# A change to a kernel

A Trainium2 kernel in raw Bass. Each change is traced through the code before it is run; then its result is given, and at the end why.

## The inputs

From the reference program:

~~~python
kernel_name = 'mk_flamingo_gated_d2_seqx_r4_0b75fa'
~~~

The reference program's inputs, by name, type and shape:

~~~text
x: float32 [2, 1024, 256]
ctx_1024: float32 [2, 77, 256]
mask_BxSxS2_bk1: bool [2, 1024, 77]
mask_BxS2_bk1: bool [2, 77]
g_xattn: float32 [2]
g_ffn: float32 [2]
L0_xattn_wq: float32 [16, 256, 64]
L0_xattn_bq: float32 [16, 64]
L0_xattn_wk: float32 [16, 256, 64]
L0_xattn_bk: float32 [16, 64]
L0_xattn_wv: float32 [16, 256, 64]
L0_xattn_bv: float32 [16, 64]
L0_xattn_wo: float32 [1024, 256]
L0_xattn_bo: float32 [256]
L0_ffn_cn_w1: float32 [256, 256]
L0_ffn_cn_b1: float32 [256]
L0_ffn_cn_w2: float32 [256, 128]
L0_ffn_cn_b2: float32 [128]
L0_ffn_cn_w3: float32 [128, 64]
L0_ffn_cn_b3: float32 [64]
L0_ffn_cn_w4: float32 [64, 1]
L0_ffn_cn_b4: float32 [1]
L0_ffn_gc_w1: float32 [256, 128]
L0_ffn_gc_b1: float32 [128]
L0_ffn_gc_w2: float32 [128, 64]
L0_ffn_gc_b2: float32 [64]
L0_ffn_gc_w3: float32 [64, 1]
L0_ffn_gc_b3: float32 [1]
L0_ffn_adaptive_range: float32 [1]
L1_xattn_Wq: float32 [256, 256]
L1_xattn_Wk: float32 [256, 256]
L1_xattn_Wv: float32 [256, 256]
L1_xattn_Wo: float32 [256, 256]
L1_ffn_w_router: float32 [256, 8]
L1_ffn_w1: float32 [8, 256, 512]
L1_ffn_w3: float32 [8, 256, 512]
L1_ffn_w2: float32 [8, 512, 256]
L1_ffn_ws1: float32 [256, 512]
L1_ffn_ws3: float32 [256, 512]
L1_ffn_ws2: float32 [512, 256]
~~~

## The kernel

This version passes the check below. Parts that the changes do not touch are left out, as marked.

~~~python
from contextlib import ExitStack
import concourse.bass as bass
from concourse import mybir
P = 128
B, S, D = 2, 1024, 256
T = B * S // P
TB = T // B
KD = D // P
NK = 77
H = 16
DK = 64
HD = D // H
PAIRS = H // 2
PW = 2 * NK
# ... lines 15 to 28 left out
G4 = 512
NG = B * S // G4
NE = 8
# ... lines 32 to 65 left out
    last = min(c * P + P, HK) - 1
    return c * P // NK, last // NK - c * P // NK + 1
class Chain:
# ... lines 69 to 79 left out
    def enter(self, turn, each):
        self.at = self.n + (self.base if isinstance(self.base, int) else 0)
        self.base, self.n, self.each = self.at + turn * each, 0, each
    def leave(self, turns):
        assert self.n == self.each, (self.n, self.each)
        self.base, self.n = self.at + turns * self.each, 0
# ... lines 86 to 92 left out
def build(nc, x, ctxT, maskT, mask1, consts, small, wk0, wv0, wq0T, wo0, bo0, cw1, cw2, cw3, cw4,
          gw1, gw2, gw3, wq1, wk1, wv1, wo1, wr, w1, w3, w2, ws1, ws3, ws2, out, dbg=None):
    st = ExitStack()
    with st:
        def sb(name, cols, dt=F32, rows=P):
            return st.enter_context(nc.sbuf_tensor(name, [rows] + (cols if isinstance(cols, list) else [cols]), dt))
        def sem(name):
            return st.enter_context(nc.semaphore(name))
        ps = st.enter_context(nc.psum_tensor("ps", [P, 8, 512], F32))
        xs = sb("x_rows", [T, D])
        con = sb("consts_sb", C_N)
        par = sb("params_sb", V_N)
        ctx = sb("ctx_sb", [KD, B * NK])
        early = sb("early", 2 * NE * KD * F)
        middle = sb("middle", NE * FC * D + T * RW)
        work = sb("work", 7392)
        late = sb("late", 7168)
        mrow_u8 = sb("mask_row_u8", [B, NK], mybir.dt.uint8, 1)
        mrf = sb("mask_row_f", [B, NK], rows=1); mval = sb("mask_valid", [4], rows=1)
        masks = sb("masks", 4 * HK // 2 + B * S // 2 + B * S // 4)
        stats = sb("stats", [T, 6]); mv = sb("mean_var", [T, 2])
        vare = sb("var_eps", T); rstd = sb("rstd", T); mhalf = sb("minus_half", T)
        mx = sb("maxes", H); den = sb("den", H); rden = sb("rden", H)
        gate = sb("gates", 4); gw = sb("gate_work", 8)
        ones_bf = sb("ones_bf", P, BF16)
        up_bf = sb("upper_bf", P, BF16)
        gcx = sb("gc_x", [KD, B]); gh1 = sb("gc_h1", B); gh2 = sb("gc_h2", B, rows=64); gtan = sb("gc_tanh", B)
        cpl = sb("coupling", 4); hb = sb("half_biases", 2)
        def cut(region, at, shape):
            n = 1
            for s in shape:
                n *= s
            v = region[:, at:at + n]
            if len(shape) == 1:
                return v
            names = "abcd"[:len(shape)]
            return v.rearrange(f"p ({' '.join(names)}) -> p {' '.join(names)}", **dict(zip(names[1:], shape[1:])))
# ... lines 130 to 134 left out
        warm = cut(work, 0, [2 * P])
# ... lines 136 to 147 left out
        st_x = cut(early, 0, [KD, NG, G4])
        xng = cut(early, 4096, [NG, 4, D])
        h1 = [cut(early, 8192 + 1024 * p, [2, G4]) for p in range(2)]
        h2 = [cut(early, 10240 + 512 * p, [G4]) for p in range(2)]
        h3 = [cut(early, 11264 + 512 * p, [G4]) for p in range(2)]
        tt = [cut(early, 12288 + 512 * p, [G4]) for p in range(2)]
        cs = cut(early, 13312, [G4]); u0 = cut(early, 13824, [G4]); u1 = cut(early, 14336, [G4])
# ... lines 155 to 157 left out
        xn = [cut(work, 256 * p, [D]) for p in range(2)]
        xnT = [cut(work, 512 + 256 * p, [KD, P]) for p in range(2)]
        qT = [cut(work, 1024 + 256 * p, [KD, P]) for p in range(2)]
        xa = cut(work, 512, [2 * KD, P])
        sc = [cut(work, 1536 + HK * p, [HK]) for p in range(2)]
        pt = [cut(work, 4000 + KC * P * p, [KC, P]) for p in range(2)]
        att = cut(work, 6560, [D])
# ... lines 165 to 173 left out
        csum = cut(late, B * 2 * PW, [KD, NG])
# ... lines 175 to 178 left out
        odd = cut(late, B * 2 * PW + KD * NG, [2])
        nets = lw + 2048
        fw1 = cut(late, nets, [KD, 256]); fw2 = cut(late, nets + 512, [KD, P]); fw3 = cut(late, nets + 768, [64])
        fw4 = late[:, nets + 832:nets + 960]
        cb3 = late[:, nets + 1408:nets + 1410]
        gwt1 = cut(late, nets + 960, [KD, P]); gwt2 = cut(late, nets + 1216, [64])
        gwt3 = late[0:64, nets + 1280:nets + 1408]
        sw13 = cut(late, 0, [2, KD, F]); sw2 = cut(late, 2048, [FC, D]); xTs = cut(late, 3072, [NG, KD, G4])
        xT = [xTs[:, (o + 2) % NG, :, :] for o in range(NG)]
        sil_s = [cut(work, 3600 + 512 * p, [G4]) for p in range(4)]
        hs = [cut(work, 512, [FC, G4]), cut(masks, 1600, [FC, G4])]
        xg2 = [cut(work, 2560 + RW * p, [RW]) for p in range(4)]
        xgT2 = [cut(work, 5648 + 512 * p, [2, KD, P]) for p in range(2)]
        xg = xg2[2:4]
        xgT = [xgT2[1][:, p, :, :] for p in range(2)]
        wb = [cut(late, 3072 * p, [2, KD, F]) for p in range(2)]
        sil2 = [cut(work, 3600 + 256 * f, [2 * P]) for f in range(FC)]
        hT2 = [cut(work, 4624 * p, [FC, 2 * P]) for p in range(2)]
        sil = [cut(work, 3600 + 512 * p, [F]) for p in range(2)]
        hh = [cut(work, 4624 + 512 * p, [F]) for p in range(2)]
# ... lines 199 to 205 stand in the diff
        cmpq = cut(masks, 1280, [NE, 2]); cnt = cut(masks, 1312, [2, NE]); under = cut(masks, 1328, [2, NE, NE])
        first = cut(masks, 1456, [2, NE]); thr = cut(masks, 1472, [2, NE])
        rem, lim, far = [cut(masks, 1488 + NE * n, [NE]) for n in range(3)]
        scn = cut(masks, 1512, [2, SLOTS]); full_n = cut(masks, 1592, [1])
        scmp = cut(masks, 0, [2, SLOTS, NE]); sdif = cut(masks, 2 * SLOTS * NE, [SLOTS])
        oh = [oh0, oh1]
        m1 = sb("top1", T); m2 = sb("top2", T); r1 = sb("route_r", T)
        esum = sb("route_sum", T); ersum = sb("route_rsum", T)
        wt = [sb(f"route_w{k}", T) for k in range(2)]
        msk = sb("route_mask", [T, NE], BF16)
        sexp = sb("slot_expert_1", SLOTS)
        sei = sb("slot_expert", SLOTS, I32)
        idx = [sb(f"row_index{k}", T, U32) for k in range(2)]
        spare = work[:, 7392 - RW:7392]
        slot_meta = sb("slot_tokens", [SLOTS, 2])
        turn = sb("turn", 1)
        to = [sb(f"out_index{k}", 1, U32) for k in range(2)]
        rows_in = nc.dram_tensor("expert_rows", (SLOTS * P, RW), F32, kind="Internal").ap()
        names = """ld_x0 ld_x ld_par ld_con vo_fill ld_ctx ld_k0 ld_k1 ld_q ld_q2 ld_v0 ld_v1 ld_o ld_mask ld_bo warm_done ld_ffn ld_l1 ld_w13 ld_w2 ld_sh ld_sh2
        dve_seq act_seq pool_seq var_done rstd_done memset_done gate_done
        su_mm su_kv su_wsum su_shift su_w su_w2 su_pa su_pb su_ea su_ed su_turn su_ta su_td bo_done ones_done su1_mm su1_dve va_fill ld_va mask_done mrow_done
# ... lines 227 to 233 stand in the diff
            return i + k // 2 + (k % 2) * TB
        def ffn_group(n):
            return n // 2 % 2 + 2 * (n % 2)
        block = st.enter_context(nc.Block())
        @block.sync
        def _(sp):
            sp.dma_start(ctx[:], ctxT).then_inc(q["ld_ctx"], 16)
            def weights(dst, src, n, name):
                a, z = 4 * P * n, 4 * P * n + 4 * P
                sp.dma_start(dst[:, :, a:z], src[:, a:z].rearrange("(k p) n -> p k n", p=P)).then_inc(q[name], 16)
            def tiles(a, z, name):
                for b in range(B):
                    t = TB * b
                    sp.dma_start(xs[:, t + a:t + z, :],
                                 x[P * (t + a):P * (t + z), :].rearrange("(t p) d -> p t d", p=P)).then_inc(q[name], 16)
            wq_rows = wq0T.rearrange("(j p) n -> p j n", p=P)
            weights(wk_s, wk0, 0, "ld_k0")
            weights(wk_s, wk0, 1, "ld_k1")
            sp.dma_start(wq_s[:, 0:4, :], wq_rows[:, 0:4, :]).then_inc(q["ld_q"], 16)
            weights(wv_s, wv0, 0, "ld_v0")
            tiles(0, 2, "ld_x0")
# ... lines 255 to 261 stand in the diff
            for dst, src in ((wv1s, wv1), (wo1s, wo1)):
                sp.dma_start(dst, src.rearrange("(k p) n -> p k n", p=P)).then_inc(q["ld_l1"], 16)
            for dst, src in ((wk1s, wk1), (wq1s, wq1)):
                for k in range(KD):
                    for m in range(2):
                        sp.dma_start(dst[:, k, P * m:P * m + P].rearrange("p (r e) -> p r e", r=4),
                                     src[P * k:P * k + P, :].rearrange("p (r m e) -> p r m e", r=4, m=2)[:, :, m, :]
                                     ).then_inc(q["ld_l1"], 16)
            for dst, src in ((fw1[:], cw1.rearrange("(k p) n -> p k n", p=P)),
# ... lines 271 to 277 stand in the diff
                sp.dma_start(rows_in[s * P:(s + 1) * P, :], spare).then_inc(q["r_zero"], 16)
            sp.dma_start(out[T * P:(T + 1) * P, :], spare[:, 0:D]).then_inc(q["st_out"], 16)
            sp.wait_ge(q["n_pv"], T)
            for e in range(NE):
                sp.dma_start(w2s[:, e, :, :], w2[e].rearrange("(f p) d -> p f d", p=P)).then_inc(q["ld_w2"], 16)
            sp.wait_ge(q["su1_dve"], 2)
            for h in range(H):
                for c in range(NK * h // P, (NK * h + NK - 1) // P + 1):
                    a, z = max(NK * h, P * c), min(NK * h + NK, P * c + P)
                    sp.dma_start(va[a - P * c:z - P * c, :, c, h - heads_of(c)[0], 0:HD],
                                 vtok[a - NK * h:z - NK * h, :, HD * h:HD * h + HD]).then_inc(q["ld_va"], 16)
            sp.wait_ge(q["f_bt"], T // 2)
            sp.wait_ge(q["ld_va"], 16 * (H + KC - 1))
            for e in range(NE):
                sp.dma_start(w13[:, e, 0, :, :], w1[e].rearrange("(k p) n -> p k n", p=P)).then_inc(q["ld_w13"], 16)
                sp.dma_start(w13[:, e, 1, :, :], w3[e].rearrange("(k p) n -> p k n", p=P)).then_inc(q["ld_w13"], 16)
            sp.wait_ge(q["a_sc"], 4 * T)
            sp.dma_start(sw13[:, 0, :, :], ws1.rearrange("(k p) n -> p k n", p=P)).then_inc(q["ld_sh"], 16)
            sp.dma_start(sw13[:, 1, :, :], ws3.rearrange("(k p) n -> p k n", p=P)).then_inc(q["ld_sh"], 16)
            sp.wait_ge(q["a_pv"], T)
            sp.dma_start(sw2, ws2.rearrange("(f p) d -> p f d", p=P)).then_inc(q["ld_sh2"], 16)
# ... lines 299 to 303 left out
            for o in range(NG - 2):
                store(o)
            sp.wait_ge(q["r_scat0"], T * 16)
            sp.wait_ge(q["r_scat1"], T * 16)
# ... lines 308 to 322 left out
            def load_weights(i, k):
                j = 2 * i + k
                e = sp.value_load(sei[0:1, bass.ds(2 * j, 1)], min_val=0, max_val=NE - 1)
                for w, src in enumerate((w1, w3)):
                    sp.dma_start(wb[k][:, w, :, :], src[bass.ds(e, 1), :, :].rearrange("a (k p) n -> p (a k) n", p=P)
# ... lines 328 to 331 left out
            sp.wait_ge(q["s_h"], 2 * FC * NG)
            load_weights(0, 0)
            load_weights(0, 1)
            store(NG - 2)
            store(NG - 1)
# ... lines 337 to 350 left out
        def _(pool):
# ... lines 352 to 388 left out
            pool.wait_ge(q["r_zero"], 16 * SLOTS)
            pool.wait_ge(q["r_row"], 1)
            for k in range(2):
                pool.wait_ge(q["r_pos"], k + 1)
# ... lines 393 to 405 left out
            pool.wait_ge(q["st_out"], 16 * (NG + 1))
# ... lines 407 to 414 left out
        def _(pe):
            def mm(o, l, r, start=True, stop=True, **kw):
                return nc.tensor.matmul(o, l, r, start=start, stop=stop, **kw)
            def tr(o, i, rows=P):
                return nc.tensor.transpose(o, i, ident[0:rows, 0:rows])
            pe.wait_ge(q["warm_done"], 1)
            for n in range(4):
                mm(ps[:, 7, 0:2 * P], warm[:, 0:P], warm)
            def project(w, n):
                for j in range(4 * n, 4 * n + 4):
                    u = j // 3
                    o = ps[:, 3 * w + u, PW * (j - 3 * u):PW * (j - 3 * u) + PW]
                    for k in range(KD):
                        last = mm(o, (wk_s, wv_s)[w][:, k, P * j:P * j + P], ctx[:, k, :], k == 0, k == KD - 1)
# ... lines 429 to 439 left out
            for t in range(T):
                last = mm(ps[:, (6, 7, 0)[t // 6], NK * (t % 6):NK * (t % 6) + NK],
# ... lines 442 to 446 left out
            def unit(n):
# ... lines 448 to 452 left out
                for j in range(j0, j1):
                    for r in range(2):
                        rows = slice(64 * r, 64 * r + 64)
                        last = mm(ps[:, UNIT_BANKS[n][r], PW * (j - j0):PW * (j - j0) + PW],
# ... lines 457 to 476 left out
            def turn_out(g):
# ... lines 478 to 485 left out
                for c in (c0, c0 + 1):
                    w = min(P, HK - P * c)
                    for m in range(KD):
                        last = tr(turned(g)[0:w, c - c0, P * m:P * m + P], voT[:, b, m, P * c:P * c + w])
                last.then_inc(q["su_turn"], 1)
            def su1(w):
                pe.wait_ge(q["ld_l1"], 160)
                pe.wait_ge(q["f_a4"], 2 * w + 3)
                if w == 0:
                    for m in range(2):
                        for k in range(KD):
                            last = mm(ps[:, 7, PW * m:PW * m + PW], wk1s[:, k, P * m:P * m + P], ctx[:, k, :],
                                      k == 0, k == KD - 1)
                else:
                    for b in range(B):
                        for k in range(KD):
                            last = mm(ps[0:NK, 7, D * b:D * b + D], ctx[:, k, NK * b:NK * b + NK], wv1s[:, k, :],
                                      k == 0, k == KD - 1)
                last.then_inc(q["su1_mm"], 1)
            def xt0(i, k):
# ... lines 506 to 508 left out
                for m in range(KD):
                    last = tr(ps[:, 5, P * m:P * m + P], xn[k % 2][:, P * m:P * m + P])
                last.then_inc(q["n_tx"], 1)
            def trans_p(i, k, pre, ready, groups=(0, 1, 2)):
# ... lines 513 to 515 left out
                for j in groups:
                    c0, c1 = PTG[j]
                    after(pe, q[pre + "_pt"], 3 * t + j - 1)
                    for c in range(c0, c1):
                        w = min(P, HK - P * c)
                        last = tr(ps[0:w, first + (k + j) % 2, P * (c - c0):P * (c - c0) + P],
                                  sc[k % 2][:, P * c:P * c + w])
                    last.then_inc(q[pre + "_tp"], 1)
            def scores0(i, k, seeded=True):
# ... lines 525 to 527 left out
                for u, (a, z) in enumerate(UNITS):
# ... lines 529 to 531 left out
                    else:
                        mm(ps[:, u, 0:n], mlhs[:, p, 0:P], spread(id_bf, 1, [NK, z - a, NK]), True, True)
                    for m in range(KD):
                        last = mm(ps[:, u, 0:n], xnT[p][:, m, :], gk[:, p, m, NK * a:NK * z], False, m == KD - 1,
                                  skip_group_check=True)
                    last.then_inc(q["n_sc"], 1)
            def pv0(i, k, groups=(0, 1, 2)):
# ... lines 539 to 542 left out
                for j in groups:
                    pe.wait_ge(q["n_pt"], 3 * t + j + 1)
                    for c in range(*PTG[j]):
                        last = mm(ps[:, 6 + p, 0:D], pt[p][:, c, :], vo[:, p, c, :], c == 0, c == KC - 1)
# ... lines 547 to 582 left out
            def to_columns(n, banks):
                g = ffn_group(n)
                pe.wait_ge(q["f_xn"], 4 * n + 4)
                for m in range(KD):
                    for j in range(4):
                        last = tr(ps[:, banks[m], P * j:P * j + P], xng[:, g, j, P * m:P * m + P])
                    last.then_inc(q["f_tx"], 1)
            def net1(n, o):
                g = ffn_group(n)
                pe.wait_ge(q["f_upd"], n + 1)
                for m in range(KD):
                    last = mm(ps[:, 4 * (n % 2) + o, :], fw1[:, m, P * o:P * o + P], st_x[:, m, g, :],
                              m == 0, m == KD - 1)
                last.then_inc(q["f_l1"], 1)
            def net2(n):
                pe.wait_ge(q["f_a1"], 2 * n + 2)
                for m in range(KD):
                    last = mm(ps[:, 4 * (n % 2) + 2, :], fw2[:, m, :], h1[n % 2][:, m, :], m == 0, m == KD - 1)
                last.then_inc(q["f_l2"], 1)
            def net3(p):
                pe.wait_ge(q["f_a2"], 2 * p + 2)
                after(pe, q["f_a4"], 2 * p)
                mm(ps[0:64, 3, :], fw3[:], h2[0])
                mm(ps[64:P, 3, :], fw3[:], h2[1]).then_inc(q["f_l3"], 1)
            def net4(p):
# ... lines 608 to 610 left out
                for k in range(2):
                    rows = slice(64 * k, 64 * k + 64)
                    mm(ps[:, 7 - 4 * k, :], fw4[rows], h3[p % 2][rows, :]).then_inc(q["f_l4"], 1)
            def to_rows(n, u, bank):
                g = ffn_group(n)
                pe.wait_ge(q["f_upd"], 2 * NG + n + 5)
                for j in range(2):
                    for m in range(KD):
                        at = P * (2 * u + j)
                        last = tr(ps[:, bank, D * j + P * m:D * j + P * m + P], st_x[:, m, g, at:at + P])
# ... lines 621 to 640 left out
            def pooled(l, r, o, n):
                pe.wait_ge(q["f_gact"] if n else q["f_gcx"], n if n else 1)
                for m in range(len(l)):
                    last = mm(o, l[m], r[m], m == 0, m == len(l) - 1)
# ... lines 645 to 673 left out
            def keep_warm(n, bank):
                for _ in range(n):
                    mm(ps[:, bank, :], fw1[:, 0, 0:P], fw1[:].rearrange("p k n -> p (k n)"))
            keep_warm(2, 1)
            def columns1(i, k, x=True, a=True):
# ... lines 679 to 682 left out
                if x:
                    pe.wait_ge(q["a_xn"], n + 1)
                    for m in range(KD):
                        last = tr(ps[:, 7, P * m:P * m + P], xn[k % 2][:, P * m:P * m + P])
                if a:
                    pe.wait_ge(q["a_att"], n - 2)
                    for m in range(KD):
                        last = tr(ps[:, 7, D + P * m:D + P * m + P], att[:, P * m:P * m + P])
                last.then_inc(q["a_tx"], 1)
            def queries(i, k, x=True, a=True):
                n = 2 * i + k
                pe.wait_ge(q["a_xt"], n + 1)
                if x:
                    for o in range(2):
                        for m in range(KD):
                            last = mm(ps[:, 7, P * o:P * o + P], wq1s[:, m, P * o:P * o + P], xa[:, m, :],
                                      m == 0, m == KD - 1)
                if a:
                    for m in range(KD):
                        last = mm(ps[:, 7, D:2 * D], xa[:, KD + m, :], wo1s[:, m, :], m == 0, m == KD - 1)
                last.then_inc(q["a_qm"], 1)
            def scores1(i, k, seeded=True):
# ... lines 705 to 707 left out
                for m in range(2):
                    for r in range(4):
# ... lines 710 to 712 left out
                        last = mm(ps[:, r, PW * m:PW * m + PW], qT[p][rows, m, :], kb1[rows, p, m, :],
# ... lines 714 to 716 left out
            def pv1(i, k):
# ... lines 718 to 720 left out
                for c in range(KC):
# ... lines 722 to 724 left out
                    last = mm(ps[:, 6, 17 * h0:17 * (h0 + n)], pt[p][:, c, :], va[:, p, c, 0:n, :],
# ... lines 726 to 740 left out
            for b in range(B):
                last = mm(ps[:, 4, NK * b:NK * b + NK], ones_bf[0:1, :], mrow[b])
# ... lines 743 to 746 left out
            for r in range(4):
                last = mm(ps[:, r, 0:4 * NK], ones_bf[0:1, :], spread(mrow[0], 1, [1, 4, NK]))
# ... lines 749 to 769 left out
                columns1(0, n + 1)
                if n > 2:
                    pe.wait_ge(q["f_res"], n + 2)
                trans_p(0, n - 1, "a", "_exp", (0, 1))
                queries(0, n + 1)
                trans_p(0, n - 1, "a", "_exp", (2,))
                pe.wait_ge(q["a_pt"], 3 * (n - 1) + 2)
                to_rows(n // 2 + 1, n % 2, 4 + n % 2)
                pv1(0, n - 1)
            pe.wait_ge(q["f_res"], 8)
            with pe.Fori(3, TB - 1) as i:
                step1(i, 0)
                step1(i, 1)
            step1(TB - 1, 0)
            step1(TB - 1, 1, nxt=False)
            def router_xt(o, bank):
                pe.wait_ge(q["r_xn"], 4 * o + 4)
                for m in range(KD):
# ... lines 788 to 801 stand in the diff
            pv1(TB - 1, 1)
            pe.wait_ge(q["a_sub"], 4 * T)
            router_xt(0, 0)
            pe.wait_ge(q["a_pt"], 3 * T)
# ... lines 806 to 813 stand in the diff
                for w in range(2):
                    for m in range(KD):
                        last = mm(ps[:, 2 * (n % 3) + w, :], sw13[:, w, m, P * f:P * f + P],
                                  xT[o][:, m, :], m == 0, m == KD - 1)
                    last.then_inc(q["s_h"], 1)
            def s_down(o, u):
                pe.wait_ge(q["s_hs"], 4 * o + 4)
                after(pe, q["s_res"], 2 * o + u - 1)
                for j in range(2):
                    for f in range(FC):
                        at = P * (2 * u + j)
                        last = mm(ps[:, 6 + u, D * j:D * j + D], hs[o % 2][:, f, at:at + P], sw2[:, f, :],
                                  f == 0, f == FC - 1)
                last.then_inc(q["s_y"], 1)
            pe.wait_ge(q["ld_sh"], 32)
            s_up(0, 0)
# ... lines 830 to 843 stand in the diff
            for t in range(1, T + 1):
# ... lines 845 to 857 stand in the diff
            s_down(1, 1)
            s_up(2, 2)
            s_up(2, 3)
            s_up(3, 0)
            s_down(2, 0)
            for f in range(1, FC):
                s_up(3, f)
            s_down(2, 1)
            def expert_of(s):
                return pe.value_load(sei[0:1, bass.ds(s, 1)], min_val=0, max_val=NE - 1)
            def d_trans(i, k):
                j = 2 * i + k
                pe.wait_ge(q[f"d_ld{k % 2}"], 32 * (i + k // 2 + 1))
                after(pe, q["d_xt"], j)
                for u in range(2):
                    for m in range(KD):
                        at = D * u + P * m
                        last = tr(ps[:, 4, at:at + P], xg2[2 * (k % 2) + u][:, P * m:P * m + P])
                last.then_inc(q["d_tx"], 1)
            def d_up(i, k, lagging=None):
# ... lines 878 to 880 left out
                for f in range(FC):
                    after(pe, q["d_hh"], 4 * j - 3 + f)
                    for w in range(2):
                        for m in range(KD):
                            last = mm(ps[:, f, 2 * P * w:2 * P * w + 2 * P],
# ... lines 886 to 891 left out
            def d_down(i, k, e=None):
# ... lines 893 to 897 left out
                for u in range(2):
                    for f in range(FC):
                        last = mm(ps[:, 7 - u, 0:D], hT2[k % 2][:, f, P * u:P * u + P],
# ... lines 901 to 907 left out
            def e_trans(i, k):
# ... lines 909 to 913 left out
                for m in range(KD):
                    last = tr(ps[:, 4, P * m:P * m + P], xg[k % 2][:, P * m:P * m + P])
                last.then_inc(q["e_tx"], 1)
            def e_up(i, k, lagging=None):
# ... lines 918 to 925 left out
                for w in range(2):
                    for m in range(KD):
                        last = mm(ps[:, 2 * p + w, :], xgT[p][:, m, :],
# ... lines 929 to 933 left out
            def e_hidden_t(i, k):
# ... lines 935 to 940 left out
                for u in range(2):
                    for f in range(2):
                        last = tr(ps[:, 5 + u, P * f:P * f + P], hh[k % 2][:, P * (2 * u + f):P * (2 * u + f) + P])
                    last.then_inc(q["e_th"], 1)
            def e_down(i, k, e=None):
# ... lines 946 to 951 left out
                for f in range(FC):
                    last = mm(ps[:, 7, 0:D], hT[k % 2][:, f, :],
# ... lines 954 to 961 left out
            pe.wait_ge(q["s_hs"], 4 * NG - 1)
            d_trans(0, 0)
            s_down(NG - 1, 0)
            s_down(NG - 1, 1)
# ... lines 966 to 992 left out
        def _(act):
            def copy(o, i):
                return nc.scalar.activation(o, i, ACT.Copy)
# ... lines 996 to 1007 left out
            for n in range(3):
                act.wait_ge(q["n_seed_mm"], n + 1)
                t0, t1 = 6 * n, min(6 * n + 6, T)
                copy(seed0[:, t0:t1, :].rearrange("p t k -> p (t k)"),
# ... lines 1012 to 1014 left out
            def even_rows(n):
                act.wait_ge(q["su_pa"], n + 1)
                copy(heads_rows(n, 0), unit_bank(n, 0)).then_inc(q["su_ea"], 1)
# ... lines 1018 to 1035 left out
            def ev_pt(i, k, pre, groups=(0, 1, 2)):
                t = 2 * i + k
                after(act, q[pre + "_pv"], t - 1)
                for j in groups:
                    c0, c1 = PTG[j]
                    act.wait_ge(q[pre + "_tp"], 3 * t + j + 1)
                    bank = ps[:, (3 if pre == "n" else 4) + (k + j) % 2, :]
                    if c1 < KC:
                        last = copy(pt[k % 2][:, c0:c1, :].rearrange("p c t -> p (c t)"), bank[:, 0:P * (c1 - c0)])
                    else:
                        copy(pt[k % 2][:, c0, :], bank[:, 0:P])
                        last = copy(pt[k % 2][0:LASTK, c0 + 1, :], bank[0:LASTK, P:2 * P])
# ... lines 1048 to 1053 left out
            def seeds0(i, k, units):
                t = 2 * i + k
                if units[0] == 0:
                    act.wait_ge(q["n_seeds"], 3)
                    copy(pick[:, k % 2, :], seed0[:, bass.ds(tile_of(i, k), 1), :].rearrange("p a n -> p (a n)")
                         ).then_inc(q["n_pick"], 1)
                    act.wait_ge(q["n_pick"], t)
                for u in units:
                    a, z = UNITS[u]
                    act.wait_ge(q["n_sub"], 3 * t - 2 + u)
                    copy(ps[:, u, 0:NK * (z - a)].rearrange("p (h t) -> p h t", t=NK),
# ... lines 1065 to 1171 left out
            def ev_columns(i, k, x=True, a=True):
# ... lines 1173 to 1176 left out
                copy(xa[:, c0:c1, :].rearrange("p k t -> p (k t)"), ps[:, 7, P * c0:P * c1]).then_inc(q["a_xt"], 1)
            def ev_q(i, k):
# ... lines 1179 to 1181 left out
                copy(qT[k % 2].rearrange("p k t -> p (k t)"), ps[:, 7, 0:D]).then_inc(q["a_q"], 1)
            def seeds(i, k, bands):
                t = 2 * i + k
                for u in bands:
                    a, z = BANDS[u]
                    act.wait_ge(q["a_sub"], 4 * t - 3 + u)
                    copy(ps[:, u, 0:NK * (z - a)].rearrange("p (h t) -> p h t", t=NK),
# ... lines 1189 to 1207 left out
            copy(seed.rearrange("p b t -> p (b t)"), ps[:, 4, 0:B * NK]).then_inc(q["seed_row"], 1)
# ... lines 1209 to 1216 left out
                step1(i, 0)
                step1(i, 1)
            step1(TB - 1, 0)
            step1(TB - 1, 1, nxt=False)
            ev_columns(TB - 1, 3, x=False)
            ev_pt(TB - 1, 1, "a")
            def ev_router(o, bank):
                for m in range(KD):
                    act.wait_ge(q["r_tx"], 2 * o + m + 1)
                    copy(xT[o][:, m, :], ps[:, bank + m, :]).then_inc(q["r_ev"], 1)
            ev_router(0, 0)
            ev_columns(TB - 1, 4, x=False)
            ev_router(1, 2)
            def s_silu(o, f):
                n = 4 * o + f
                act.wait_ge(q["s_h"], 2 * n + 1)
                after(act, q["s_hs"], n - 3)
                nc.scalar.activation(sil_s[n % 4], ps[:, 2 * (n % 3), :], ACT.Silu).then_inc(q["s_sil"], 1)
# ... lines 1235 to 1246 stand in the diff
                j = 2 * i + k
                act.wait_ge(q["d_tx"], j + 1)
                after(act, q["d_h"], 4 * j - 4)
                copy(xgT2[k % 2].rearrange("p u k t -> p (u k t)"), ps[:, 4, :]).then_inc(q["d_xt"], 1)
            def d_silu(i, k):
                j = 2 * i + k
                for f in range(FC):
                    act.wait_ge(q["d_h"], 4 * j + f + 1)
                    after(act, q["d_hh"], 4 * j - 3 + f)
                    nc.scalar.activation(sil2[f], ps[:, f, 0:2 * P], ACT.Silu).then_inc(q["d_sil"], 1)
            def e_xt(i, k):
                s = 2 * i + k
                act.wait_ge(q["e_tx"], s + 1)
                if isinstance(s, int) and s < 2:
                    act.wait_ge(q["d_h"], 4 * DOUBLES - 4)
                else:
                    act.wait_ge(q["e_h"], 2 * (s - 1))
                copy(xgT[k % 2].rearrange("p k t -> p (k t)"), ps[:, 4, 0:D]).then_inc(q["e_xt"], 1)
            def e_ht(i, k):
# ... lines 1266 to 1270 left out
                copy(hT[k % 2][:, 0:2, :].rearrange("p f t -> p (f t)"), ps[:, 5, 0:2 * P]).then_inc(q["e_hTa"], 1)
# ... lines 1272 to 1307 left out
        @block.vector
        def _(dve):
            v = nc.vector
            seq = Chain(dve, q["dve_seq"])
            def norm_stats(tile):
                seq.mark(v.bn_stats(stats[:, tile, :], xs[:, tile, :]))
            def norm(o, tile):
                return v.tensor_scalar(o, xs[:, tile, :], mv[:, tile, 0:1], rstd[:, tile:tile + 1]
                                       if isinstance(tile, int) else rstd[:, bass.ds(tile, 1)],
                                       ALU.subtract, ALU.mult)
            def variances(n):
                a, z = NORMS[n]
                seq.sync()
                for b in range(B):
                    for t in range(TB * b + 2 * a, TB * b + 2 * z):
                        seq.mark(v.bn_aggr(mv[:, t, :], stats[:, t, :]))
                seq.sync()
                v.tensor_scalar(quarters(vare[:])[:, :, a:z, :], quarters(mv[:, :, 1])[:, :, a:z, :], EPS, None,
# ... lines 1326 to 1331 stand in the diff
            for p in range(2):
                seq.mark(v.memset(pt[p][:, KC - 1, :], 0.0))
            seq.sync()
            for p in range(2):
                seq.mark(v.memset(pt[p][BO_ROW:BO_ROW + 1, KC - 1, :], 1.0))
            dve.wait_ge(q["ld_par"], 16)
            seq.mark(v.tensor_scalar(hb[:, 0:1], par[:, V_GB3:V_GB3 + 1], 0.5, None, ALU.mult))
            seq.mark(v.tensor_scalar(hb[:, 1:2], par[:, V_CB4:V_CB4 + 1], 0.5, None, ALU.mult))
            def keys_values(w, u):
                j0, j1 = 3 * u, min(3 * u + 3, PAIRS)
                col, o = ((V_BK, ks), (V_BV, vs))[w]
                dve.wait_ge(q["su_mm"], 3 * w + u + 1)
                v.tensor_tensor(o[:, j0:j1, :], ps[:, 3 * w + u, 0:PW * (j1 - j0)].rearrange("p (j n) -> p j n", n=PW),
                                spread(par[:, col + j0:col + j1], 2, [P, j1 - j0, PW]), ALU.add).then_inc(q["su_kv"], 1)
            def shifts(j0):
                seq(v.tensor_tensor(shift[:, j0:j0 + 4], par[:, V_BQ + j0:V_BQ + j0 + 4], wsum[:, j0:j0 + 4], ALU.subtract))
                v.tensor_scalar(shift[:, j0:j0 + 4], shift[:, j0:j0 + 4], 1.0 / D, None, ALU.mult
                                ).then_inc(q["su_shift"], 1)
# ... lines 1350 to 1395 left out
            def su1_build(w):
                dve.wait_ge(q["su1_mm"], w + 1)
                if w == 0:
                    src = ps[:, 7, 0:2 * PW].rearrange("p (m b t) -> p m b t", m=2, b=B)
                    for b in range(B):
                        for m in range(2):
                            last = v.tensor_tensor(kb1[:, b, m, :].rearrange("p (h t) -> p h t", h=2),
                                                   spread(src[:, m, b, :], 1, [P, 2, NK]), spread(odd, 2, [P, 2, NK]), ALU.mult)
# ... lines 1404 to 1406 left out
            def soft(i, k, pre):
                t = 2 * i + k
                after(dve, q[pre + "_tp"], 3 * t - 3)
                if pre == "n":
                    for u, (a, z) in enumerate(UNITS):
                        dve.wait_ge(q["n_sc"], 3 * t + u + 1)
                        n = z - a
                        src = ps[:, u, 0:NK * n].rearrange("p (h t) -> p h t", h=n)
                        seq(v.tensor_reduce(mx[:, a:z], src, AX.X, ALU.max))
                        v.tensor_tensor(sc[k % 2][:, NK * a:NK * z].rearrange("p (h t) -> p h t", h=n), src,
                                        spread(mx[:, a:z], 2, [P, n, NK]), ALU.subtract).then_inc(q["n_sub"], 1)
                else:
                    for u in (0, 2):
                        dve.wait_ge(q["a_sc"], 4 * t + u + 2)
                        src = ps[:, u:u + 2, 0:4 * NK].rearrange("p c (h t) -> p c h t", h=4)
                        top = mx[:, 4 * u:4 * u + 8].rearrange("p (c h) -> p c h", c=2)
                        seq(v.tensor_reduce(top, src, AX.X, ALU.max))
                        o = sc[k % 2][:, 4 * NK * u:4 * NK * (u + 2)].rearrange("p (c h t) -> p c h t", c=2, h=4)
                        v.tensor_tensor(o, src, spread(top, 3, [P, 2, 4, NK]), ALU.subtract).then_inc(q["a_sub"], 2)
# ... lines 1426 to 1504 left out
            dve.wait_ge(q["f_upd"], NG)
# ... lines 1506 to 1526 left out
            def ffn_out(n, u, bank, turn):
# ... lines 1528 to 1530 left out
                v.scalar_tensor_tensor(xx, ps[:, bank, :], gate[:, 2:3], xx, ALU.mult,
# ... lines 1532 to 1594 left out
            dve.wait_ge(q["rstd_done"], 8)
            xn0(3, 2, "a")
            norm_stats(tile_of(3, -2))
            step1(3, 1)
            with dve.Fori(4, TB - 1) as i:
                seq.enter(i - 4, 8)
                step1(i, 0)
                step1(i, 1)
            seq.leave(TB - 5)
            tiles_of = [[t + j for t in GROUPS[2 * n:2 * n + 2] for j in range(4)] for n in range(2)]
            step1(TB - 1, 0, nxt=False)
            variances(8)
            step1(TB - 1, 1, nxt=False, last=True)
            att1(TB - 1, 0)
            normed(9, tiles_of[0], lambda t: xn4[:, t, :], "r_xn")
            res1(TB - 1, 0, last=True)
            norm_stats(tile_of(TB - 1, 0))
            att1(TB - 1, 1)
# ... lines 1613 to 1624 stand in the diff
                dve.wait_ge(q["s_sil"], n + 1)
                after(dve, q["s_y"], 2 * o - 2)
                v.tensor_tensor(hs[o % 2][:, f, :], sil_s[n % 4], ps[:, 2 * (n % 3) + 1, :],
                                ALU.mult).then_inc(q["s_hs"], 1)
            def s_out(o, u):
                dve.wait_ge(q["s_y"], 2 * o + u + 1)
                t = GROUPS[o] + 2 * u
                xx = xs[:, t:t + 2, :].rearrange("p t d -> p (t d)")
                v.scalar_tensor_tensor(xx, ps[:, 6 + u, :], gw[:, 0:1], xx, ALU.mult, ALU.add).then_inc(q["s_res"], 1)
                dve.wait_ge(q["s_res"], 2 * o + u + 1)
            full = [P, T, NE]
            rev = spread(con[:, C_RE:C_RE + NE], 1, full)
            def one_hot(o, scores, top):
                seq(v.tensor_reduce(top[:], scores[:], AX.X, ALU.max))
                seq(v.tensor_tensor(ra[:], scores[:], spread(top[:], 2, full), ALU.is_equal))
                seq(v.tensor_tensor(ra[:], ra[:], rev, ALU.mult))
                seq(v.tensor_reduce(r1[:], ra[:], AX.X, ALU.max))
                seq(v.tensor_tensor(o[:], ra[:], spread(r1[:], 2, full), ALU.is_equal))
            flat = "p t e -> p (t e)"
            def slots():
                dve.wait_ge(q["r_rank"], 1)
# ... lines 1646 to 1675 left out
                for k in range(2):
                    v.tensor_copy(idx[k][:], (m1, m2)[k][:]).then_inc(q["r_pos"], 1)
# ... lines 1678 to 1680 left out
                                    ALU.is_le))
                seq(v.tensor_reduce(scn[:], scmp[:], AX.X, ALU.add))
                seq(v.tensor_tensor(sdif[:], scn[:, 1, :], scn[:, 0, :], ALU.subtract))
                seq(v.scalar_tensor_tensor(sdif[:], scn[:, 1, :], 0.0, sdif[:], ALU.is_gt, ALU.mult))
                seq(v.tensor_tensor(sexp[:], scn[:, 0, :], sdif[:], ALU.add))
                v.tensor_scalar(sei[:], sexp[:], -1.0, None, ALU.add).then_inc(q["r_exp"], 1)
                dve.wait_ge(q["r_exp"], 1)
            def route_weights():
                dve.wait_ge(q["r_e"], 1)
                seq.mark(v.tensor_reduce(esum[:], esc[:], AX.X, ALU.add))
                for k in range(2):
                    seq.mark(v.tensor_tensor((ra, lg2)[k][:], esc[:], oh[k][:], ALU.mult))
                seq.sync()
                seq.mark(v.reciprocal(ersum[:], esum[:]))
                for k in range(2):
                    seq.mark(v.tensor_reduce(wt[k][:], (ra, lg2)[k][:], AX.X, ALU.add))
                seq.sync()
                seq.mark(v.scalar_tensor_tensor(trow[:, :, D + 1], wt[1][:], gw[:, 1:2], ersum[:], ALU.mult, ALU.mult))
# ... lines 1699 to 1712 stand in the diff
            seq.mark(v.tensor_copy(trow[:, :, D], con[:, C_TK:C_TK + T]))
            seq(v.scalar_tensor_tensor(lg2[:].rearrange(flat), oh[0][:].rearrange(flat), -BIG,
# ... lines 1715 to 1730 stand in the diff
            s_out(1, 1)
            s_prod(2, 2)
            s_prod(2, 3)
            s_prod(3, 0)
            s_out(2, 0)
            for f in range(1, FC):
                s_prod(3, f)
            s_out(2, 1)
            s_out(3, 0)
            s_out(3, 1)
            def meta_of(s, rows, ready, each=1):
                meta = slot_meta[:, bass.ds(s, 1), :].rearrange("p a n -> p (a n)")
                v.scalar_tensor_tensor(meta[:, 1:2], rows[:, D + 3:D + 4], sexp[:, bass.ds(s, 1)],
                                       rows[:, D + 2:D + 3], ALU.is_equal, ALU.mult).then_inc(q["e_pick"], 1)
                v.tensor_copy(meta[:, 0:1], rows[:, D:D + 1])
                dve.wait_ge(q["e_pick"], s + 1)
                v.tensor_tensor(meta[:, 1:2], meta[:, 1:2], rows[:, D + 1:D + 2], ALU.add).then_inc(q[ready], each)
            def weighted(s, k, ready, count, rows):
# ... lines 1749 to 1822 left out
def kernel(**inputs):
# ... lines 1824 to 1856 left out
    arrays = {
# ... lines 1858 to 1869 left out
        "wr": a["L1_ffn_w_router"], "w1": a["L1_ffn_w1"], "w3": a["L1_ffn_w3"], "w2": a["L1_ffn_w2"],
# ... lines 1871 to 1882 left out
~~~

## The check

Each version is built for the chip and then run in the instruction-level simulator with its race detector on. The run must end, and the outputs must be finite and agree with the reference within bounds. A version can fail by a data race, a semaphore race, a deadlock, NaN or inf, wrong values, a read of memory that it has not written, or a refusal by the build. The simulator fills memory that was never written with NaN and refuses most reads of bytes that still belong to an earlier tile. The race detector takes semaphore waits and drains, with what follows from them, as order. Queue order serves between TensorE's matmuls and transposes, except in the row-tile case below; on another engine it does not order a compute instruction's write after an earlier compute instruction's read, whatever the distance. It also counts as data races, when nothing orders them, two engines on one PSUM bank and 32-partition quadrant, reads included; two matmuls from different row tiles of one tiling mode into one bank and quadrant; and two Pool instructions in which different Q7 cores both read or both write the same 16 partitions, the cores being counted from each operand's start partition. A wait on an engine's compute instruction covers its earlier compute instructions. Most reads of SBUF or PSUM bytes last written under another tensor's name are refused, padding included.

## Change 1, to the kernel above

~~~diff
--- before.py
+++ after.py
@@ -199,7 +199,8 @@
         hT = [cut(work, 512 * p, [FC, P]) for p in range(2)]
         yo = [cut(work, 1024 + 256 * p, [D]) for p in range(2)]
         seed = cut(masks, 3700, [B, NK])
-        wrs = sb("w_router", [KD, NE])
+        wrs = sb("w_router", [KD, 32])
+        lgT = cut(work, 6816, [G4])
         lg, lg2, ra, oh0, oh1, esc, rank = [cut(masks, T * NE * n, [T, NE]) for n in range(7)]
         below = cut(masks, T * NE * 7, [NE, NE])
         cmp_ = cut(masks, T * NE * 9, [NE, T // 2])
@@ -227,7 +228,7 @@
         seed_mm seed_row n_seed_mm n_seeds n_pick n_seed n_xn n_tx n_xt n_sc n_sub n_exp n_p n_tp n_pt n_pv n_res
         f_xn f_tx f_ev f_gcx f_gmm f_gact f_cpl f_l1 f_l2 f_l3 f_l4 f_a1 f_a2 f_a3 f_tanh f_a4 f_prod f_sum f_upd f_bt f_res
         a_mask a_seed a_xn a_tx a_xt a_qm a_q a_sc a_sub a_exp a_tp a_pt a_pv a_att a_res
-        r_xn r_tx r_ev r_lg r_lgc r_e r_esc r_mask r_rank r_pos r_zero r_row r_scat0 r_scat1
+        r_xn r_tx r_ev r_lg r_lgT r_lgx r_lgc r_e r_esc r_mask r_rank r_pos r_zero r_row r_scat0 r_scat1
         s_h s_sil s_hs s_y s_res d_ld0 d_ld1 d_lw0 d_lw1 r_exp d_tx d_xt d_h d_sil d_hh d_y d_meta e_ld0 e_ld1 e_tx e_xt e_h e_sil e_hh e_th e_hTa e_hTv e_y e_yc e_pick e_meta e_to e_turn e_add st_out""".split()
         q = {n: sem(n) for n in names}
         def tile_of(i, k):
@@ -255,7 +256,7 @@
             weights(wv_s, wv0, 1, "ld_v1")
             sp.dma_start(wq_s[:, 4:8, :], wq_rows[:, 4:8, :]).then_inc(q["ld_q2"], 16)
             sp.dma_start(wo_s, wo0.rearrange("(j p) n -> p j n", p=P)).then_inc(q["ld_o"], 16)
-            sp.wait_ge(q["vo_fill"], 1)
+            sp.wait_ge(q["vo_fill"], 2)
             for b in range(B):
                 sp.dma_start(vo[BO_ROW:BO_ROW + 1, b, KC - 1, :], bo0).then_inc(q["ld_bo"], 16)
             tiles(2, TB, "ld_x")
@@ -271,7 +272,7 @@
                              (fw2[:], cw2.rearrange("(k p) n -> p k n", p=P)), (fw3[:], cw3), (fw4[0:64], cw4), (fw4[64:P], cw4),
                              (cb3[0:64, :], small[0:64, V_CB3:V_CB3 + 2]), (cb3[64:P, :], small[0:64, V_CB3:V_CB3 + 2]),
                              (gwt1[:], gw1.rearrange("(k p) n -> p k n", p=P)), (gwt2[:], gw2), (gwt3[:], gw3),
-                             (wrs[:], wr.rearrange("(k p) n -> p k n", p=P))):
+                             (wrs[:, :, 0:NE], wr.rearrange("(k p) n -> p k n", p=P))):
                 sp.dma_start(dst, src).then_inc(q["ld_ffn"], 16)
             sp.wait_ge(q["memset_done"], 1)
             for s in range(SLOTS):
@@ -788,14 +789,17 @@
                     for j in range(4):
                         last = tr(ps[:, bank + m, P * j:P * j + P], xn4[:, GROUPS[o] + j, P * m:P * m + P])
                     last.then_inc(q["r_tx"], 1)
-            def logits(o, bank):
-                pe.wait_ge(q["r_ev"], 2 * o + 2)
+            def logits():
+                pe.wait_ge(q["r_ev"], 2 * NG)
+                for m in range(KD):
+                    for o in range(NG):
+                        last = mm(ps[32 * o:32 * o + 32, 6, :], wrs[:, m, :], xT[o][:, m, :], m == 0, m == KD - 1)
+                last.then_inc(q["r_lg"], 1)
+            def logit_rows():
+                pe.wait_ge(q["r_lgT"], 1)
                 for j in range(4):
-                    at = NE * (4 * (o % 2) + j)
-                    for m in range(KD):
-                        last = mm(ps[:, bank, at:at + NE], xT[o][:, m, P * j:P * j + P], wrs[:, m, :],
-                                  m == 0, m == KD - 1)
-                last.then_inc(q["r_lg"], 1)
+                    last = tr(ps[:, 7, P * j:P * j + P], lgT[:, P * j:P * j + P])
+                last.then_inc(q["r_lgx"], 1)
             columns1(TB - 1, 3, x=False)
             trans_p(TB - 1, 1, "a", "_exp")
             queries(TB - 1, 3, x=False)
@@ -806,8 +810,6 @@
             columns1(TB - 1, 4, x=False)
             router_xt(1, 2)
             queries(TB - 1, 4, x=False)
-            logits(0, 5)
-            logits(1, 5)
             def s_up(o, f):
                 n = 4 * o + f
                 after(pe, q["s_hs"], n - 2)
@@ -830,14 +832,16 @@
             s_up(0, 1)
             pe.wait_ge(q["a_res"], T)
             router_xt(2, 6)
-            pe.wait_ge(q["r_lgc"], 1)
-            router_xt(3, 4)
-            pe.wait_ge(q["r_ev"], 2 * NG)
             s_up(0, 2)
-            logits(2, 6)
-            logits(3, 6)
+            pe.wait_ge(q["r_ev"], 2 * NG - 2)
+            router_xt(3, 6)
             s_up(0, 3)
+            logits()
             s_up(1, 0)
+            logit_rows()
+            s_up(1, 1)
+            pe.wait_ge(q["ld_sh2"], 16)
+            s_down(0, 0)
             pe.wait_ge(q["r_mask"], 1)
             rhs = msk[:].rearrange("p t e -> p (t e)")
             mm(ps[:, 7, 0:T * NE], up_bf[:], rhs, True, True, skip_group_check=True)
@@ -845,13 +849,10 @@
                 last = mm(ps[:, 7, t * NE:(T + 1) * NE], ones_bf[:], rhs[:, 0:(T + 1 - t) * NE], False, True,
                           skip_group_check=True)
             last.then_inc(q["r_rank"], 1)
-            pe.wait_ge(q["ld_sh2"], 16)
-            s_down(0, 0)
-            s_up(1, 1)
+            s_up(1, 2)
+            s_up(1, 3)
             pe.wait_ge(q["r_pos"], 1)
             s_down(0, 1)
-            s_up(1, 2)
-            s_up(1, 3)
             s_up(2, 0)
             s_down(1, 0)
             s_up(2, 1)
@@ -1235,12 +1236,18 @@
             s_silu(0, 0)
             s_silu(0, 1)
             ev_router(2, 6)
-            ev_router(3, 4)
             s_silu(0, 2)
+            ev_router(3, 6)
             s_silu(0, 3)
+            act.wait_ge(q["r_lg"], 1)
+            copy(lgT, ps[:, 6, :]).then_inc(q["r_lgT"], 1)
+            s_silu(1, 0)
+            s_silu(1, 1)
             act.wait_ge(q["r_esc"], 1)
             nc.scalar.activation(esc[:], esc[:], ACT.Exp).then_inc(q["r_e"], 1)
-            for o in range(1, NG):
+            s_silu(1, 2)
+            s_silu(1, 3)
+            for o in range(2, NG):
                 for f in range(FC):
                     s_silu(o, f)
             def d_xt(i, k):
@@ -1326,6 +1333,7 @@
                                 ALU.add).then_inc(q["var_done"], 1)
             v.memset(warm, 0.0).then_inc(q["warm_done"], 1)
             v.memset(vo[64:P, :, KC - 1, :], 0.0).then_inc(q["vo_fill"], 1)
+            v.memset(wrs[:], 0.0).then_inc(q["vo_fill"], 1)
             seq.mark(v.memset(spare, 0.0))
             seq.mark(v.memset(ones_bf[:], 1.0))
             seq.mark(v.memset(den[:], 0.0))
@@ -1613,12 +1621,13 @@
             res1(TB - 1, 1, last=True)
             norm_stats(tile_of(TB - 1, 1))
             variances(9)
-            def logits_in(n):
-                dve.wait_ge(q["r_lg"], 2 * n + 2)
-                lg4 = lg[:].rearrange("p (a b t) e -> p a b t e", a=2, b=2)[:, :, n, :, :]
-                v.tensor_copy(lg4, ps[:, 5 + n, 0:8 * NE].rearrange("p (a t e) -> p a t e", a=2, e=NE)
-                              ).then_inc(q["r_lgc"], 1)
-                dve.wait_ge(q["r_lgc"], n + 1)
+            def logits_in():
+                dve.wait_ge(q["r_lgx"], 1)
+                lg4 = lg[:].rearrange("p (a b t) e -> p a b t e", a=2, b=2)
+                src = ps[:, 7, :].rearrange("p (t b a e) -> p b a t e", t=4, b=2, a=2)
+                for b in range(2):
+                    v.tensor_copy(lg4[:, :, b, :, :], src[:, b, :, :, 0:NE]).then_inc(q["r_lgc"], 1)
+                dve.wait_ge(q["r_lgc"], 2)
             def s_prod(o, f):
                 n = 4 * o + f
                 dve.wait_ge(q["s_h"], 2 * n + 2)
@@ -1699,14 +1708,14 @@
                 seq(v.tensor_tensor(wt[0][:], wt[0][:], wt[1][:], ALU.subtract))
                 v.scalar_tensor_tensor(trow[:, :, D + 2], wt[0][:], gw[:, 1:2], ersum[:], ALU.mult,
                                        ALU.mult).then_inc(q["r_row"], 1)
-            logits_in(0)
             normed(10, tiles_of[1], lambda t: xn4[:, t, :], "r_xn")
             s_prod(0, 0)
             seq.mark(v.tensor_scalar(gw[:, 0:1], gate[:, 3:4], 1.0 / 3.0, None, ALU.mult))
             seq(v.tensor_scalar(gw[:, 1:2], gate[:, 3:4], 2.0 / 3.0, None, ALU.mult))
             s_prod(0, 1)
             s_prod(0, 2)
-            logits_in(1)
+            s_prod(0, 3)
+            logits_in()
             one_hot(oh[0], lg, m1)
             v.tensor_tensor(esc[:], lg[:], spread(m1[:], 2, full), ALU.subtract).then_inc(q["r_esc"], 1)
             seq.mark(v.tensor_scalar(trow[:, :, D + 3], r1[:], -1.0, float(NE + 1), ALU.mult, ALU.add))
@@ -1715,16 +1724,15 @@
                                        lg[:].rearrange(flat), ALU.mult, ALU.add))
             one_hot(oh[1], lg2, m2)
             v.tensor_tensor(msk[:], oh[0][:], oh[1][:], ALU.add).then_inc(q["r_mask"], 1)
-            s_prod(0, 3)
+            s_prod(1, 0)
             route_weights()
-            s_prod(1, 0)
+            s_prod(1, 1)
+            s_out(0, 0)
             slots()
-            s_out(0, 0)
+            s_prod(1, 2)
             slot_experts()
-            s_prod(1, 1)
+            s_prod(1, 3)
             s_out(0, 1)
-            s_prod(1, 2)
-            s_prod(1, 3)
             s_prod(2, 0)
             s_out(1, 0)
             s_prod(2, 1)
~~~

### Trace

1. Hunks in order.
 - `wrs` grows from [KD,8] to [KD,32]. New `lgT` is work[6816:7328].
 - New semaphores `r_lgT` and `r_lgx`.
 - SP waits `vo_fill` 2 instead of 1, and the `wr` load goes to `wrs[:, :, 0:NE]`.
 - PE: `logits` becomes one call over four 32-partition blocks of bank 6, and `logit_rows` transposes `lgT` into bank 7.
 - PE: the calls `logits(0, 5)` and `logits(1, 5)` before `s_up` are removed.
 - PE: `router_xt(3, ...)` moves from bank 4 to bank 6. The `r_lgc` wait goes, and `s_down(0,0)`, the rank matmuls and `s_up(1,*)` are reordered.
 - ACT: `ev_router(3, 6)` comes after `s_silu(0, 2)`, a copy to `lgT` is added, and the silus around Exp move.
 - DVE: memset of `wrs`; `logits_in` is called once and reads bank 7; the `s_prod`/`s_out` order changes.

2. `wrs`: who writes columns 8..31? `v.memset(wrs[:], 0.0)` increments `vo_fill`, the second increment after the one for `vo`. SP waits for 2 before the `ld_bo` DMAs, and the `wr` load stands later on SP. Memset and load are thereby ordered. The growth is 192 bytes per partition. A DVE memset of fp32 in SBUF is legal.

3. New `logits`: lhsT is [128,32], rhs is [128,512], and the output is `ps[32*o:32*o+32, 6, :]`, 512 fp32 columns, exactly one bank. Do the interleaved groups damage one another? The order is m=0 for o=0..3, then m=1 for o=0..3. The Trainium skill's PSUM page clears written-bits by bank and quadrant, so the start at o=1 leaves quadrant 0's bits alone. All four share one row tile and differ only in column tile, which is permitted in one bank. The group is sound.

4. `logit_rows` and `logits_in`: `lgT` row 32*o+e holds expert e of group o. The transpose of block j puts token rows in partitions and column 128*j+32*o+e in bank 7. The DVE view `(t b a e)` with t=4, b=2, a=2 leaves e=32, so o = 2*b+a. The target is `lg4[a, b, t]`, tile 8a+4b+t. Group o would then begin at 8*(o%2)+4*(o//2), that is 0, 8, 4, 12. The old code put groups 0 and 1 in bank 5 as a=0,1 with n=0, the same mapping. The values agree.

5. Banks 6 and 7 across the tail. `router_xt(2, 6)` follows `a_res` T. `router_xt(3, 6)` follows `r_ev` 6, which is reached once groups 0, 1 and 2 are copied out. `logits` waits `r_ev` 8. `logit_rows` waits `r_lgT` 1, and bank 7's last reader was `ev_router(3, 6)`, covered by `r_ev` 8. `s_down(0, 0)` writes bank 6 after `r_lgT`, whose copy read bank 6. The rank matmuls write bank 7 after `r_mask`, which DVE raises after its bank 7 copies. `s_down(0, 1)` follows `r_pos`. These are ordered.

6. Deadlock? PE `s_up(0, 3)` needs `s_hs` 1. `s_up(1, 0)` (n=4) needs 2, `s_up(1, 1)` needs 3, `s_up(1, 2)` needs 4 and `s_up(1, 3)` needs 5. `s_down(0, 0)` needs `s_hs` 4. DVE does `s_prod(0,0..3)` before waiting `r_lgx`, giving 4, and `s_prod(1, 0)` after `r_mask` gives 5 before `slots`. ACT raises `s_sil` through `s_silu(1, 1)` before `r_esc`; `s_silu(1, 1)` is n=5 and needs `s_hs` 2. `s_out(0, 0)` needs `s_y` 1, from `s_down(0, 0)`. `s_prod(1, 2)` follows `slots` with PE at `s_up(1, 2)`, which needs only `r_rank` behind it. No cycle appears.

7. The removed calls took waits with them. Old `logits(0, 5)` had `pe.wait_ge(q["r_ev"], 2 * o + 2)` = 2, and `logits(1, 5)` had `r_ev` 4. Both stood directly before `s_up(0, 0)`. Does another wait now protect banks 0..3? Banks 0,1 first: `router_xt(0, 0)` wrote them and ACT's `ev_router(0, 0)` reads them. PE then runs `queries(TB - 1, 4, x=False)`, with `pe.wait_ge(q["a_xt"], n + 1)` = 19, n = 18. ACT's 19th `a_xt` is `ev_columns(TB - 1, 4, x=False)`, issued after `ev_router(0, 0)`. That wait covers the reads of banks 0,1 and the write of `xT[0]`, so `s_up(0, 0)` is ordered.

8. Banks 2,3: `router_xt(1, 2)` writes them and increments `r_tx` to 3 and 4. ACT's `ev_router(1, 2)` reads `ps[:, 2, :]` and `ps[:, 3, :]`, raising `r_ev` to 3 and 4. In ACT's queue it stands after `ev_columns(TB - 1, 4, x=False)`, so `a_xt` 19 says nothing of it. PE then has `ld_sh` 32 (a load of weights, gated by `a_sc`), `s_up(0, 0)` with n-2 = -2, and `s_up(0, 1)` with `after(pe, q["s_hs"], n - 2)` = -1, which no count can make into a wait for ACT. `s_up(0, 1)` has n=1 and writes `ps[:, 2 * (1 % 3) + w, :]`, banks 2 and 3, all 128 partitions. The next waits, `a_res` T, `r_xn` 12 and `r_ev` 6, come after it. The body of `s_up` and these neighbours are all printed. Nothing orders PE's write after ACT's read: an overwrite hazard on the same bytes and a bank conflict too.

9. `lgT` against `spare`: the four `xg2` tiles fit 2560..3600 with RW=260 (`trow` uses up to D+3), so `spare` is work[7132:7392] and overlaps `lgT` at 7132..7327. SP's zeroing DMAs read `spare`. The printed wait on `r_zero` is on Pool, followed by `r_row`, which is later than `lgT`. No printed wait on `r_zero` stands before ACT's copy. Left-out lines could hold one, or another wait may cover the reads, so this is only a possible, weaker finding.

10. Weighing: arithmetic, shapes, legality and deadlock close. The removed `r_ev` 4 wait leaves `s_up(0, 1)` racing `ev_router(1, 2)` on banks 2 and 3, independent of schedule for a detector that goes by waits. It comes before the `lgT` overlap. The forecast is a data race.

Verdict before the run: it fails with a data race (chance of passing: 4 in 100).

### Result

The version failed with a data race.

~~~text
PsumBankConflict: PSUM bank conflict (core 0): PE WRITE(ps) and the earlier Activation READ(ps) both use PSUM bank 2, partitions 0-31, and nothing orders them: the earlier instruction is Activation instruction #446 and engine PE is only synchronized with Activation instructions through #445.
Prior Instruction I-4233 : ACT Activation wait:S[r_tx]>=3 out=[dt.float32@late_set+6144:[[7168, 128], [1, 512]]] in=[dt.float32@ps_set+1024:[[4096, 128], [1, 512]], 0, 1, 0] func=ActivationFunctionType.Copy  update:S[r_ev]++1
Current Instruction I-2152 :  PE Matmult out=[dt.float32@ps_set+1024:[[4096, 128], [1, 512]]] in=[dt.float32@late_set+5120:[[7168, 128], [1, 512]], dt.float32@late_set+128:[[7168, 128], [1, 128]]] start_tensor_calc=True stop_tensor_calc=False tile_size=(128, 128) tile_position=(0, 0) 
~~~

## Trying a fix

Step 8 found it: `s_up(0, 1)`, PE I-2152, overwrites bank 2 while ACT #446, `ev_router(1, 2)`, may still read it; `a_xt` reaches only #445. PE needs `r_ev` 4 there. Step 9's overlap is mended too: `lgT` moves off `spare` onto `att`, which is spent.

~~~diff
--- before.py
+++ after.py
@@ -201,5 +201,5 @@
         seed = cut(masks, 3700, [B, NK])
         wrs = sb("w_router", [KD, 32])
-        lgT = cut(work, 6816, [G4])
+        lgT = cut(work, 6560, [G4])
         lg, lg2, ra, oh0, oh1, esc, rank = [cut(masks, T * NE * n, [T, NE]) for n in range(7)]
         below = cut(masks, T * NE * 7, [NE, NE])
@@ -830,4 +830,5 @@
             pe.wait_ge(q["ld_sh"], 32)
             s_up(0, 0)
+            pe.wait_ge(q["r_ev"], 4)
             s_up(0, 1)
             pe.wait_ge(q["a_res"], T)
~~~

`r_ev` 4 needs only transposes that PE issued earlier, so the wait cannot close a cycle, and it covers banks 2 and 3. `lgT` now ends at 7072, below `spare` at 7132; PE's last read of `att` precedes `r_lg`, and the later `xgT2[1]` writes wait for PE through `d_tx`. The remaining risk is a left-out user of those columns or another fault hidden so far. A pass is likely. Chance of passing: 83 in 100.

The patched version passed the check.

The pass confirms the `r_ev` wait: it cures the race on banks 2 and 3, in the simulator, since the patched version was not run on a chip. It keeps `s_up(0, 1)`, and what PE issues after it, behind the two copies of `ev_router(1, 2)`; `s_up(0, 0)` is still free of that wait. Moving `lgT` takes it off `spare`, but a fault there is not proven; with RW taken as 260, its end at 7072 stays below 7132.

## Why change 1 failed

The deciding rule, from the Trainium skill's PSUM page, is that two engines on one bank and quadrant need an order. Before the change, the waits on `r_ev` 2 and 4 inside `logits(0, 5)` and `logits(1, 5)` gave it.

A chip could be harmed, wherever the two meet in time: the page says such overlap raises `PSUM_COLLISION` with wrong reads, and an early matmul would also overwrite the router columns.

The trace in hindsight. Step 8 decided it, after step 7 had noticed the waits removed with the calls. Both steps hold, and so do their numbers.

Step 9's overlap, columns 7132 to 7327 of `work`, recounts with RW as 260. The failing run reported only the bank conflict, and the patched version moved `lgT` away, so the runs shown do not settle whether the zeroing DMAs are ordered before the `lgT` copy.

The pass bears out steps 3 to 6 for the simulator, with the added wait and the moved `lgT` in place.

To carry over. When a block of matmuls is removed or moved, list the waits it carried and check, for each bank and quadrant, that the next TensorE writer is still ordered, by its own wait or through others, after the last reader on the other engine. A wait met by an earlier instruction in that engine's queue does not cover a later read.
